# A change to a kernel

A Trainium2 kernel in Tile. Each change is traced through the code before it is run; then its result is given, and at the end why.

## The inputs

From the reference program:

~~~python
kernel_name = 'mk_gnn_ffn_d4_gnn_r8_af9ec4'
~~~

The reference program's inputs, by name, type and shape:

~~~text
x: float32 [384, 512]
src: int32 [6144]
dst: int32 [6144]
L0_gnn_Wv: float32 [512, 512]
L0_gnn_bv: float32 [512]
L0_gnn_Ww: float32 [1024, 1024]
L0_gnn_bw: float32 [1024]
L0_gnn_Wa: float32 [128, 1]
L0_gnn_ba: float32 [1]
L0_gnn_gamma: float32 [512]
L0_gnn_beta: float32 [512]
L1_gnn_W0: float32 [512, 512]
L1_gnn_b0: float32 [512]
L1_gnn_W1: float32 [512, 512]
L1_gnn_b1: float32 [512]
L1_gnn_W2: float32 [512, 512]
L1_gnn_b2: float32 [512]
L1_gnn_gn_weight: float32 [512]
L1_gnn_gn_bias: float32 [512]
L1_gnn_gn_mean_scale: float32 [512]
L1_ffn_w_up: float32 [256, 512]
L1_ffn_w_down: float32 [512, 256]
L2_gnn_W: float32 [512, 512]
L2_gnn_b: float32 [512]
L2_ffn_w_gating: float32 [512, 6]
L2_ffn_gamma: float32 [512]
L2_ffn_w1: float32 [6, 512, 256]
L2_ffn_w2: float32 [6, 256, 512]
L3_gnn_W_self: float32 [512, 512]
L3_gnn_W_neigh: float32 [512, 512]
L3_gnn_bias: float32 [512]
L3_gnn_gamma: float32 [512]
L3_gnn_beta: float32 [512]
L3_ffn_gate_w: float32 [64, 512]
L3_ffn_gate_b: float32 [64]
L3_ffn_w1: float32 [64, 512, 256]
L3_ffn_w3: float32 [64, 512, 256]
L3_ffn_w2: float32 [64, 256, 512]
~~~

## The kernel

This version passes the check below. Parts that the changes do not touch are left out, as marked.

~~~python
from contextlib import ExitStack
import concourse.bass as bass
import concourse.tile as tile
from concourse import mybir
from concourse._compat import with_exitstack
from concourse.ap import dram_disjoint_views
F32 = mybir.dt.float32
F16 = mybir.dt.float16
BF16 = mybir.dt.bfloat16
I32 = mybir.dt.int32
AF = mybir.ActivationFunctionType
OP = mybir.AluOpType
AX = mybir.AxisListType
P = 128
N = 384
NT = N // P
D = 512
KC = D // P
E = 6144
EC = E // P
H0 = 8
HD0 = D // H0
# ... lines 23 to 26 left out
NEG = -1.0e30
W_BUFS = 7
MORE = 4
PLACED = 3
STATIC = 7
SINGLES = 14
HALF = P // 2
FAR = 1.0e6
AHEAD = 4
GQ_BUFS = 8
FETCH = 7
LAG = 2
FILL = D
DIRECT = 2
BLOCKS = [(r,) for r in range(STATIC)]
_twos = [(r, r + 1) for r in range(SINGLES, 64, 2)]
for _r in range(STATIC, SINGLES):
    BLOCKS += _twos[:3] + [(_r,)]
    _twos = _twos[3:]
BLOCKS += _twos
GROUPS = [[(r,) for r in c] for c in (range(4), range(4, STATIC), range(STATIC, 11), range(11, SINGLES))]
_twos = [(r, r + 1) for r in range(SINGLES, 64, 2)]
GROUPS += [_twos[i:i + 5] for i in range(0, len(_twos), 5)]
class WeightStream:
    def __init__(self, loads, slots):
        self.loads, self.slots = loads, slots
        self.tiles, self.taken = [], 0
    def load(self, n=1):
        for _ in range(n):
            self.tiles.append(self.loads[len(self.tiles)]())
    def take(self, n=1, ahead=True):
        first, self.taken = self.taken, self.taken + n
        if ahead:
            self.load(max(0, min(len(self.loads), first + self.slots) - len(self.tiles)))
# ... lines 61 to 68 stand in the diff
                self.last = getattr(self.engine, name)(*args, **kwargs)
            return self.last
        return call
@with_exitstack
def gnn_ffn_kernel(ctx: ExitStack, tc: tile.TileContext, a, out: bass.AP):
    nc = tc.nc
    V, S, G, T = nc.vector, nc.scalar, nc.gpsimd, nc.tensor
    const = ctx.enter_context(tc.tile_pool(name="const", bufs=1))
    wpool = ctx.enter_context(tc.tile_pool(name="weights", bufs=W_BUFS))
    layers = ExitStack()
    act = layers.enter_context(tc.tile_pool(name="act", bufs=2, side="right"))
    rows = layers.enter_context(tc.tile_pool(name="rows", bufs=3, side="right"))
    sm = ctx.enter_context(tc.tile_pool(name="small", bufs=3))
    dram = ctx.enter_context(tc.tile_pool(name="dram", bufs=1, space=bass.MemoryType.DRAM))
    ps = ctx.enter_context(tc.tile_pool(name="ps", bufs=3, space=bass.MemoryType.PSUM))
    pt = ctx.enter_context(tc.tile_pool(name="pt", bufs=2, space=bass.MemoryType.PSUM))
    flip = [0]
    def evacuate(dst, src):
        flip[0] ^= 1
        if flip[0]:
            V.tensor_copy(dst, src)
        else:
            S.copy(dst, src)
    x = const.tile([P, NT, D], F32, name="x")
    for t in range(NT):
        (nc.scalar if t == 1 else nc.sync).dma_start(x[:, t, :], a["x"][t * P:(t + 1) * P, :])
    srci = const.tile([P, EC], I32, name="srci")
    dsti = const.tile([P, EC], I32, name="dsti")
    nc.scalar.dma_start(dsti, a["dst"].rearrange("(p c) -> p c", c=EC))
    nc.scalar.dma_start(srci, a["src"].rearrange("(p c) -> p c", c=EC))
    def load_kn(src, k, n, queue=nc.sync):
        def load():
            w = wpool.tile([P, 4 * D], F32, name="w8")
            v = w.rearrange("p (k n) -> p k n", k=k)
            queue.dma_start(v, src.rearrange("(k p) n -> p k n", p=P))
# ... lines 104 to 107 left out
            w = wpool.tile([P, 4 * D], F32, name="w8")
# ... lines 109 to 121 left out
    def load_expert(j, r):
        def load():
            with tc.issue_after(issued[-1].ins) if issued else ExitStack():
                e = r if r < STATIC else expert_of(order[0], r)
                own = j % (W_BUFS + MORE) < W_BUFS
                w = (wpool if own else more[0]).tile([P, 2, KC, 2 * P], F32, name="w8")
                for i, n in enumerate(("L3_ffn_w1", "L3_ffn_w3")):
                    last = nc.sync.dma_start(w[:, i], a[n][bass.ds(e, 1)].rearrange("o (p k) n -> p (o k) n", p=P))
                got = [w, None]
                second.append((own, e, got))
                while len(second) > (2 if j < E3 - 1 else 0):
                    own, e, to = second.pop(0)
                    to[1] = (late if own else more)[0].tile([P, 2, D], F32, name="w4")
                    last = nc.sync.dma_start(to[1], a["L3_ffn_w2"][bass.ds(e, 1)].rearrange("o (p k) n -> p (o k) n", p=P))
# ... lines 136 to 140 left out
    stream = WeightStream(
# ... lines 142 to 155 left out
    jp = const.tile([P, P], I32, name="jp")
    G.iota(jp, pattern=[[1, P]], base=0, channel_multiplier=-1)
    ident = const.tile([P, P], F32, name="ident")
    known = V.tensor_scalar(ident, jp, 0.0, None, op0=OP.is_equal)
    identb = const.tile([P, P], BF16, name="identb")
    V.tensor_scalar(identb, jp, 0.0, None, op0=OP.is_equal)
    before = const.tile([P, P], F32, name="before")
    V.tensor_scalar(before, jp, 0.0, None, op0=OP.is_lt)
    nodes = const.tile([P, N], F32, name="nodes")
    G.iota(nodes, pattern=[[1, N]], base=0, channel_multiplier=0, allow_small_or_imprecise_dtypes=True)
    down16 = const.tile([P, 16], F32, name="down16")
    G.iota(down16, pattern=[[-1, 16]], base=16, channel_multiplier=0, allow_small_or_imprecise_dtypes=True)
    up16 = const.tile([P, 16], F32, name="up16")
    G.iota(up16, pattern=[[1, 16]], base=0, channel_multiplier=0, allow_small_or_imprecise_dtypes=True)
    first8 = const.tile([P, 8, 8], F32, name="first8")
    G.iota(first8, pattern=[[-1, 8], [1, 8]], base=0, channel_multiplier=0, allow_small_or_imprecise_dtypes=True)
    V.tensor_scalar(first8, first8, 0.0, None, op0=OP.is_lt)
    trib = const.tile([P, P], BF16, name="trib")
    V.tensor_scalar(trib, jp, 0.0, None, op0=OP.is_gt)
    slots = const.tile([P, P], F32, name="slots")
    G.iota(slots, pattern=[[1, P]], base=1, channel_multiplier=0, allow_small_or_imprecise_dtypes=True)
    lane = const.tile([P, 1], F32, name="lane")
    G.iota(lane, pattern=[[0, 1]], base=1, channel_multiplier=1, allow_small_or_imprecise_dtypes=True)
    onesb = const.tile([P, P], BF16, name="onesb")
    V.memset(onesb, 1.0)
    ones = const.tile([P, P], F32, name="ones")
    V.memset(ones, 1.0)
    first_row = const.tile([64, 64], F32, name="first_row")
    V.tensor_scalar(first_row, nodes[:64, :64], -1.0, float(STATIC), op0=OP.mult, op1=OP.add)
    V.tensor_scalar(first_row, first_row, 0.0, 1000.0, op0=OP.max, op1=OP.mult)
    first_col = const.tile([64, 1], F32, name="first_col")
    V.tensor_scalar(first_col, lane[:64, :], -1.0, float(STATIC + 1), op0=OP.mult, op1=OP.add)
    V.tensor_scalar(first_col, first_col, 0.0, 1000.0, op0=OP.max, op1=OP.mult)
    eid = const.tile([64, 1], F32, name="eid")
# ... lines 190 to 195 stand in the diff
        return rooted
    def normalized(src, dst):
        st = sm.tile([P, 6], F32, name="st")
        mv = sm.tile([P, 2], F32, name="mv")
        rs = sm.tile([P, 1], F32, name="rs")
        V.bn_stats(st, src)
        V.bn_aggr(mv, st)
        rsqrt(rs, mv[:, 1:2], bias=eps)
        if dst is None:
            return mv[:, 0:1], rs
        return V.tensor_scalar(dst, src, mv[:, 0:1], rs, op0=OP.subtract, op1=OP.mult)
    def turn(src, xT, t, kc=KC, dt=F32):
        p = pt.tile([P, kc, P], dt, name="tp")
        for k in range(kc):
            T.transpose(p[:, k, :], src[:, k * P:(k + 1) * P], ident if dt == F32 else identb)
        return S.copy(xT[:, :, t * P:(t + 1) * P], p)
    def features(name="xT", kc=KC, dt=F32, pool=act, **kw):
        return pool.tile([P, kc, N], dt, name=name, **kw)
    def rows_tile():
        return act.tile([P, NT, D], F32, name="xn")
    def project(p, xT, t, w, kc=KC, start=True, stop=True):
        for k in range(kc):
            last = T.matmul(p, lhsT=xT[:, k, t * P:(t + 1) * P], rhs=w(k), start=start and k == 0,
                            stop=stop and k == kc - 1)
        return last
    def bc(v, shape, axis):
        return v.unsqueeze(axis).to_broadcast(shape)
    xn, xT = rows_tile(), features()
    with tc.issue_after(known.ins):
        for t in range(NT):
            normed = normalized(x[:, t, :], xn[:, t, :])
            started = turn(xn[:, t, :], xT, t)
    res = xn
    graph = layers.enter_context(tc.tile_pool(name="graph", bufs=1, side="right"))
    AT = graph.tile([P, NT, N], F32, name="AT")
# ... lines 231 to 233 left out
    mats = [dram.tile([N * N, H0], F32, name=f"mat{i}") for i in range(2)]
    attention = ExitStack()
    att = attention.enter_context(tc.tile_pool(name="att", bufs=1))
    vals = att.tile([P, NT, D], F32, name="vals")
    plin = att.tile([P, NT, H0], F32, name="plin")
    with ExitStack() as s1:
# ... lines 240 to 250 left out
        behind = ExitStack()
# ... lines 252 to 256 left out
        V.scalar_tensor_tensor(kidx, srcf, float(N), dstf, op0=OP.mult, op1=OP.add)
# ... lines 258 to 261 left out
        V.tensor_scalar(wa_lin, wa, 0.01, None, op0=OP.mult)
        wa_relu = one.tile([P, 2 * HD0], F32, name="wa_relu")
        V.tensor_scalar(wa_relu, wa, 0.99, None, op0=OP.mult)
# ... lines 265 to 268 left out
        heads = [P, H0, 2 * HD0]
# ... lines 270 to 276 left out
        hot = {}
# ... lines 278 to 288 left out
                pT = pt.tile([P, NT, P], BF16, name="tp")
# ... lines 290 to 294 left out
        for t in range(NT):
            sb = ep.tile([P, EL], F32, name="gq", bufs=GQ_BUFS)
            for cs in halves:
                p = ps.tile([P, D], F32, name="mm")
                shown = project(p, xT, t, lambda k: ww[k // 2][:, k % 2, cs])
# ... lines 300 to 304 left out
        for t in range(NT):
            with tc.issue_after(shown.ins), tc.issue_after(ended.ins):
                sb = ep.tile([P, EW], F32, name="gp", bufs=5)
                pp = wpool.tile([P, 4 * D], F32, name="w8")[:, :3 * D].bitcast(BF16).rearrange(
                    "p (i n) -> p i n", i=3)
                for h, cs in enumerate(halves):
                    p = ps.tile([P, D], F32, name="mm")
                    shown = project(p, xT, t, lambda k: ww[2 + k // 2][:, k % 2, cs])
# ... lines 313 to 325 left out
        with tc.tile_pool(name="pa", bufs=1, space=bass.MemoryType.PSUM) as pa:
            pc = [pa.tile([P, N], F32, name=f"pc{t}") for t in range(NT)]
# ... lines 328 to 342 left out
            sums, counts = {}, []
            def scatter(c):
                return G.indirect_dma_start(out=mats[c % 2],
                                     out_offset=bass.IndirectOffsetOnAxis(ap=kidx[:, c:c + 1], axis=0),
                                     in_=sums.pop(c), in_offset=None)
# ... lines 348 to 352 left out
                    z = [ps.tile([P, D], F32, name="mm") for h in range(2)]
# ... lines 354 to 373 left out
            for c in range(EC):
                behind = ExitStack()
# ... lines 376 to 386 left out
                if c + 1 < EC:
                    multi[c + 1] = multiplied(c + 1)
                    marks.append(counts[-1])
                gp, gq = fetched.pop(c)
                z = multi.pop(c)
                lin = ep.tile([P, H0], F32, name="lin8")
                V.tensor_copy(lin, gq[:, EW:])
                w8 = sums[c] = ep.tile([P, H0], F32, name="w8", bufs=6)
                wide = bc(wa_relu, [P, H0, 2 * HD0], 1)
                if z is None:
                    V.tensor_add(gp, gp, gq[:, :EW])
                    g3 = gp.rearrange("p (h k) -> p h k", h=H0)
                    done = V.scalar_tensor_tensor(g3, g3, 0.0, wide, op0=OP.max, op1=OP.mult)
                else:
                    relu = ep.tile([P, EW], F32, name="relu", bufs=2)
                    g3 = relu.rearrange("p (h k) -> p h k", h=H0)
                    HH = H0 // 2
                    for h in range(2):
                        c8 = slice(h * HH, (h + 1) * HH)
                        done = V.scalar_tensor_tensor(g3[:, c8, :], z[h].rearrange("p (h k) -> p h k", h=HH), 0.0,
                                                      wide[:, c8, :], op0=OP.max, op1=OP.mult)
                for h in range(by_scalar(c)):
                    j = ep.tile([P, 2 * HD0], F32, name="junk", bufs=2)
                    summed = S.activation(j, g3[:, h, :], AF.Identity, accum_out=w8[:, h:h + 1])
                marks.append(summed)
                with tc.issue_after(done.ins):
                    while later:
                        done = later.pop(0)()
                marks.append(done)
                added.append(g3[:, by_scalar(c):, :])
                later.append(lambda c=c, lin=lin: add_linear(c, lin))
                behind.close()
                if c in (4, 12, 20, 28):
                    with tc.issue_after(summed.ins):
                        stream.load()
                        if c == 4:
# ... lines 423 to 616 stand in the diff
    with tc.issue_after(started.ins):
        nc.scalar.dma_start(cols, a["L1_gnn_cols"])
    quant = ExitStack()
    qp = quant.enter_context(tc.tile_pool(name="quant", bufs=2))
    wq = qp.tile([P, 4 * D], BF16, name="wq", bufs=1)
    def ternary():
        w = stream.take()
        p = ps2.tile([P, 2], F32, name="acc")
        T.matmul(p, lhsT=ones, rhs=wscale, start=True, stop=True)
        V.tensor_scalar(wscale, p, 1.0 / (2 * D * P), 1e-5, op0=OP.mult, op1=OP.max)
        winv = sm.tile([P, 2], F32, name="winv")
        V.reciprocal(winv, wscale)
        for i in range(4):
            c = slice(i * D, (i + 1) * D)
            r = qp.tile([P, D], F32, name="rnd")
            V.tensor_scalar(r, w[:, c], winv[:, i // 2:i // 2 + 1], 1.0, op0=OP.mult, op1=OP.min)
# ... lines 633 to 639 stand in the diff
            pw = [ps.tile([P, D], F32, name="mm") for t in range(NT)]
            for k in range(KC):
                for t in range(NT):
# ... lines 643 to 649 stand in the diff
            p = ps2.tile([P, N], F32, name="acc")
            for s in range(NT):
                T.matmul(p, lhsT=xw[:, s, f * P:(f + 1) * P], rhs=SN[:, s, :], start=s == 0, stop=s == NT - 1)
            mean = sm.tile([P, 1], F32, name="mean")
            var = sm.tile([P, 1], F32, name="var")
            S.activation(hT[:, f, :], p, AF.Relu, bias=cols[:, i, f:f + 1], accum_out=mean)
            V.tensor_scalar(mean, mean, cols[:, 5, f:f + 1], 1.0 / N, op0=OP.mult, op1=OP.mult)
            V.tensor_scalar(hT[:, f, :], hT[:, f, :], mean, None, op0=OP.subtract)
            j = qp.tile([P, N], F32, name="sq")
            S.activation(j, hT[:, f, :], AF.Square, accum_out=var)
            rsqrt(var, var, bias=eps, scale=1.0 / N)
            V.tensor_mul(var, var, cols[:, 3, f:f + 1])
            V.tensor_scalar(hT[:, f, :], hT[:, f, :], var, cols[:, 4, f:f + 1], op0=OP.mult, op1=OP.add)
# ... lines 663 to 668 stand in the diff
    upq = wq[:, :2 * D].rearrange("p (k n) -> p k n", k=KC)
    downq = wq[:, 2 * D:].rearrange("p (k n) -> p k n", k=2)
    F1 = 2 * P
    less = const.tile([P, 1], F32, name="less")
    V.memset(less, -MAGIC)
    def quantized(src, q, i):
        big = sm.tile([P, 1], F32, name="big", bufs=6)
        V.tensor_reduce(big, src, AX.X, OP.max, apply_absolute_value=True)
        V.tensor_scalar(big, big, 1e-5, None, op0=OP.max)
        scale = sm.tile([P, 1], F32, name="scale")
        V.reciprocal(scale, big)
        V.tensor_scalar(scale, scale, 127.0, None, op0=OP.mult)
        r = qp.tile(list(src.shape), F32, name="rnd")
        V.tensor_scalar(r, src, scale, MAGIC, op0=OP.mult, op1=OP.add)
        S.activation(q, r, AF.Identity, bias=less)
        V.tensor_scalar(big, big, wscale[:, i:i + 1], 1.0 / 127.0, op0=OP.mult, op1=OP.mult)
        return big
    qT, q1T = features("qT", KC, BF16, qp), features("q1T", 2, BF16, qp)
    xn = rows_tile()
    qs, scales = [], []
    for t in range(NT):
        V.tensor_add(x[:, t, :], x[:, t, :], back[t])
        normalized(x[:, t, :], xn[:, t, :])
        qs.append(qp.tile([P, D], BF16, name="q", bufs=3))
        scales.append(quantized(xn[:, t, :], qs[t], 0))
    ups = []
    for t in range(NT):
        turn(qs[t], qT, t, KC, BF16)
        ups.append(ps2.tile([P, F1], F32, name="acc"))
        project(ups[t], qT, t, lambda k: upq[:, k, :])
    for t in range(NT):
        h1 = qp.tile([P, F1], F32, name="h1")
        V.tensor_scalar(h1, ups[t], scales[t], 127.0, op0=OP.mult, op1=OP.min)
        V.tensor_scalar(h1, h1, 0.0, MAGIC, op0=OP.max, op1=OP.add)
        V.tensor_scalar(h1, h1, MAGIC, None, op0=OP.subtract)
        qs[t] = qp.tile([P, F1], BF16, name="q1", bufs=3)
        scales[t] = quantized(h1, qs[t], 1)
    xn, xT = rows_tile(), features()
    for t in range(NT):
        turn(qs[t], q1T, t, 2, BF16)
        p = ps2.tile([P, D], F32, name="acc")
# ... lines 710 to 716 left out
    scaled = ExitStack()
# ... lines 718 to 723 left out
        p = ps.tile([P, D], F32, name="mm")
# ... lines 725 to 727 left out
    with tc.issue_after(shown.ins):
        gamma = row("L2_ffn_gamma")
    xn, xg = rows_tile(), rows_tile()
    for t in range(NT):
        p = ps2.tile([P, D], F32, name="acc")
# ... lines 733 to 735 left out
        S.activation(r, p, AF.Relu, scale=dis[:, t:t + 1])
# ... lines 737 to 740 left out
    moe = ctx.enter_context(tc.tile_pool(name="moe", bufs=2))
    def experts(xT, load, count, func, weights, weight):
        def hidden(e):
            gate, value, w2 = load()
# ... lines 745 to 747 left out
                p = ps.tile([P, N], F32, name="mm")
# ... lines 749 to 752 left out
                    p = ps.tile([P, N], F32, name="mm")
# ... lines 754 to 759 left out
                p = ps2.tile([P, D], F32, name="acc")
# ... lines 761 to 763 left out
        with tc.tile_pool(name="hidden", bufs=3) as hp:
            waiting = [hidden(0)]
            weights()
            for e in range(1, count):
                waiting.append(hidden(e))
                if e > 1:
                    output(e - 2, *waiting.pop(0))
            for e in (count - 2, count - 1):
                output(e, *waiting.pop(0))
# ... lines 773 to 779 left out
    xT = features()
# ... lines 781 to 791 left out
        p = ps2.tile([E2, N], F32, name="acc")
# ... lines 793 to 796 left out
        p = pt.tile([P, NT, E2], F32, name="tp")
# ... lines 798 to 807 left out
        V.tensor_tensor(comb, pr, bc(g1, sh6, 2), op=OP.is_equal)
        V.tensor_mul(comb, comb, bc(down16[:, :E2], sh6, 1))
        V.tensor_reduce(g2, comb, AX.X, OP.max)
        V.tensor_tensor(comb, comb, bc(g2, sh6, 2), op=OP.is_equal)
# ... lines 812 to 825 left out
    gamma, beta = row("L3_gnn_gamma"), row("L3_gnn_beta")
    b = row("L3_gnn_bias")
    xn, xT = rows_tile(), features()
# ... lines 829 to 833 left out
        p = ps.tile([P, D], F32, name="mm")
# ... lines 835 to 839 left out
    for t in range(NT):
        p = ps2.tile([P, D], F32, name="acc")
# ... lines 842 to 846 left out
        mean, rs = normalized(h, None)
        V.scalar_tensor_tensor(h, h, mean, gamma, op0=OP.subtract, op1=OP.mult)
# ... lines 849 to 852 left out
    xT = gT
# ... lines 854 to 862 left out
        p = ps.tile([P, E3], F32, name="mm")
# ... lines 864 to 882 left out
        V.tensor_scalar(rank, rank, 3.5, None, op0=OP.is_lt)
# ... lines 884 to 892 left out
    plain = T, V, S, G
    T, V, S, G = (InTurn(tc, engine) for engine in plain)
    layers.close()
    more.append(ctx.enter_context(tc.tile_pool(name="more", bufs=MORE, side="right", reuse_waits="tile")))
    stream.slots += MORE
    s3 = ExitStack()
    ex = s3.enter_context(tc.tile_pool(name="experts", bufs=2))
    pickb = moe.tile([P, NT, E3], BF16, name="pickb", bufs=1)
    V.tensor_copy(pickb, pick)
    prow = ps2.tile([E3, E3], F32, name="acc")
    for t in range(NT):
        T.matmul(prow, lhsT=onesb[:, :E3], rhs=pickb[:, t, :], start=t == 0, stop=t == NT - 1)
    pcol = ps2.tile([E3, 1], F32, name="acc")
    for t in range(NT):
        T.matmul(pcol, lhsT=pickb[:, t, :], rhs=onesb[:, 0:1], start=t == 0, stop=t == NT - 1)
    p = ps.tile([P, NT, E3], F32, name="mm")
    T.matmul(p, lhsT=trib, rhs=pickb, start=True, stop=False)
# ... lines 910 to 916 left out
    ahead = moe.tile([E3, E3], F32, name="ahead", bufs=1)
    V.scalar_tensor_tensor(ahead, crow, ccol, before[:E3, :E3], op0=OP.is_equal, op1=OP.mult)
    rankcol = moe.tile([E3, 1], F32, name="rankcol", bufs=1)
    V.scalar_tensor_tensor(ahead, crow, ccol, ahead, op0=OP.is_gt, op1=OP.add, accum_out=rankcol)
# ... lines 921 to 923 left out
    V.scalar_tensor_tensor(place0, p, 1.0, pick, op0=OP.add, op1=OP.mult)
    ordi = moe.tile([1, E3], I32, name="ordi", bufs=1)
    p = ps2.tile([1, E3], F32, name="acc")
    T.matmul(p, lhsT=eid, rhs=perm, start=True, stop=True)
# ... lines 928 to 934 left out
        p = pt.tile([P, KC, P], F32, name="tp")
# ... lines 936 to 951 left out
    for src in (place0, pick):
        p = (pt if src is place0 else ps).tile([E3, N], F32, name="tp" if src is place0 else "mm")
# ... lines 954 to 957 left out
    left = moe.tile([P, NT, E3], F32, name="left", bufs=1)
# ... lines 959 to 976 left out
    def choose(g):
        chosen[g] = []
        for b in GROUPS[g]:
# ... lines 980 to 984 left out
            else:
                src = place0 if b[0] < STATIC else place
# ... lines 987 to 990 left out
        p = ps.tile([P, len(blocks), 2, 6], F32, name="mm")
# ... lines 992 to 996 left out
    def table(g, p):
# ... lines 998 to 1004 left out
        src = ex.tile([P, n], I32, name=f"src{g}", bufs=1)
        dst = ex.tile([P, n], I32, name=f"dst{g}", bufs=1)
# ... lines 1007 to 1012 left out
        V.tensor_scalar(none, num, 0.0, FAR, op0=OP.is_equal, op1=OP.mult)
        V.scalar_tensor_tensor(node, num, -1.0, none, op0=OP.add, op1=OP.add)
        V.tensor_copy(src, node)
        V.scalar_tensor_tensor(none, num, 8.0, none, op0=OP.mult, op1=OP.add)
# ... lines 1017 to 1020 left out
        G.indirect_dma_start(out=rows_of[i % AHEAD], out_offset=None, in_=xnd,
                             in_offset=bass.IndirectOffsetOnAxis(ap=tables[BLOCKS[i]][0], axis=0),
                             bounds_check=N - 1, oob_is_err=False)
    def turned(i):
        p = pt.tile([P, KC, P], F32, name="tp")
# ... lines 1026 to 1034 left out
        p = ps.tile([P, 2, 2 * P], F32, name="mm")
# ... lines 1036 to 1043 left out
        p = pt.tile([P, 2, P], F32, name="tp")
# ... lines 1045 to 1047 left out
        hT = ex.tile([P, 2, P], F32, name="hT")
# ... lines 1049 to 1053 left out
        p = ps.tile([P, D], F32, name="mm") if direct else ps2.tile([P, D], F32, name="acc")
# ... lines 1055 to 1058 left out
        V.tensor_scalar(ye, p, tables[b][2], None, op0=OP.mult)
        if direct:
            return i, ye
        G.indirect_dma_start(out=shares[i % 4], out_offset=bass.IndirectOffsetOnAxis(ap=tables[b][1], axis=0),
                             in_=ye, in_offset=None, bounds_check=8 * N - 1, oob_is_err=False)
# ... lines 1064 to 1066 left out
            sums.extend(ps2.tile([P, D], F32, name="acc") for t in range(NT))
        to = moe.tile([P, N], F32, name="turn", bufs=2)
        V.tensor_scalar(to, nodes, tables[b][3], None, op0=OP.is_equal)
# ... lines 1070 to 1073 left out
    back = []
    def gathered_back(t):
        pool = more[0] if t == 0 else wpool
        parts_ = [(pool.tile([P, 4, D], F32, name="w8"), 4) for _ in range(2)]
# ... lines 1078 to 1093 left out
        for turn, dst in zip(turns, (place, weight)):
            p = ps.tile([P, NT, E3], F32, name="mm")
# ... lines 1096 to 1100 left out
        V.tensor_scalar(hasb, place, 0.5, None, op0=OP.is_gt)
        p = ps2.tile([P, E3], F32, name="acc")
# ... lines 1103 to 1105 left out
        V.scalar_tensor_tensor(most, p, float(N), limit, op0=OP.add, op1=OP.subtract)
# ... lines 1107 to 1109 left out
        turns.append(moe.tile([E3, N], F32, name="turn", bufs=2))
# ... lines 1111 to 1140 left out
        waiting = i, turned_hidden(hid), ws
# ... lines 1142 to 1166 left out
        others = [r[:, j, :] for r, m in others for j in range(m)]
# ... lines 1168 to 1172 left out
    T, V, S, G = plain
# ... lines 1174 to 1178 left out
        V.tensor_tensor(far, place, bc(limit, [P, NT, E3], 1), op=OP.is_gt)
        V.tensor_mul(far, far, weight)
        for r in range(E3):
            w = wpool.tile([P, 4 * D], F32, name="w8")
# ... lines 1183 to 1193 left out
                p = ps.tile([P, N], F32, name="mm")
# ... lines 1195 to 1197 left out
                p = ps.tile([P, N], F32, name="mm")
# ... lines 1199 to 1202 left out
                p = ps2.tile([P, D], F32, name="acc")
# ... lines 1204 to 1231 left out
~~~

## The check

Each version is built for the chip and then run in the instruction-level simulator with its race detector on. The run must end, and the outputs must be finite and agree with the reference within bounds. A version can fail by a data race, a semaphore race, a deadlock, NaN or inf, wrong values, a read of memory that it has not written, or a refusal by the build. The simulator fills memory that was never written with NaN and refuses most reads of bytes that still belong to an earlier tile. Tile gives a tile its slot at its first write; tiles of one tag take their slots in the order in which the code first writes them, while other ready work may be reordered; a deadlock over slots is found when the kernel is built. The race detector takes semaphore waits and drains, with what follows from them, as order. Queue order serves between TensorE's matmuls and transposes, except in the row-tile case below; on another engine it does not order a compute instruction's write after an earlier compute instruction's read, whatever the distance. It also counts as data races, when nothing orders them, two engines on one PSUM bank and 32-partition quadrant, reads included; two matmuls from different row tiles of one tiling mode into one bank and quadrant; and two Pool instructions in which different Q7 cores both read or both write the same 16 partitions, the cores being counted from each operand's start partition. A wait on an engine's compute instruction covers its earlier compute instructions. Most reads of SBUF or PSUM bytes last written under another tensor's name are refused, padding included.

## Change 1, to the kernel above

~~~diff
--- before.py
+++ after.py
@@ -61,8 +61,8 @@
         got = self.tiles[first:first + n]
         return got if n > 1 else got[0]
 class InTurn:
-    def __init__(self, tc, engine):
-        self.tc, self.engine, self.last = tc, engine, None
+    def __init__(self, tc, engine, last=None):
+        self.tc, self.engine, self.last = tc, engine, last
     def __getattr__(self, name):
         def call(*args, **kwargs):
             with self.tc.issue_after(self.last.ins) if self.last is not None else ExitStack():
@@ -190,6 +190,8 @@
     V.tensor_scalar(eid, lane[:64, :], -1.0, None, op0=OP.add)
     eps = const.tile([P, 1], F32, name="eps")
     V.memset(eps, LN_EPS)
+    less_half = const.tile([P, 1], F32, name="less_half")
+    V.memset(less_half, -0.5)
     def rsqrt(dst, src, bias=0.0, scale=1.0):
         rooted = S.activation(dst, src, AF.Sqrt, bias=bias, scale=scale)
         V.reciprocal(dst, dst)
@@ -423,194 +425,327 @@
                             bv = row("L0_gnn_bv")
             done = later.pop()()
             for c in range(EC - LAG, EC):
-                scatter(c)
-            with tc.issue_after(done.ins):
-                for t in range(NT):
-                    counted = V.tensor_copy(AT[:, t, :], pc[t])
+                scattered = scatter(c)
+            plain = T, V, S, G
+            T, V, S, G = (InTurn(tc, *e) for e in zip(plain, (counts[-1], done, summed, scattered)))
+            wv = stream.take(ahead=False)
+            def valued(t):
+                p = pt.tile([P, D], F32, name="tp")
+                project(p, xT, t, lambda k: wv[:, k, :], stop=False)
+                T.matmul(p, lhsT=ones[0:1, :], rhs=bv[0:1, :], start=False, stop=True)
+                return p
+            pv = [valued(0), valued(1)]
+            dis = graph.tile([P, NT], F32, name="dis")
+            for t in range(NT):
+                S.activation(AT[:, t, :], pc[t], AF.Identity, accum_out=dis[:, t:t + 1])
     ps2 = ctx.enter_context(tc.tile_pool(name="ps2", bufs=3, space=bass.MemoryType.PSUM))
-    up_rows = bc(up16, [P, 2, 16], 1)
-    down_rows = bc(down16, [P, 3, 16], 1)
-    def shifted(x, xn):
-        hot = sm.tile([P, 3, 16], F32, name="hot")
-        V.tensor_scalar(hot, xn[:, 64:112].rearrange("p (f k) -> p f k", f=3), 0.5, None, op0=OP.is_gt)
-        V.tensor_mul(hot, hot, down_rows)
-        top = sm.tile([P, 3], F32, name="top")
-        V.tensor_reduce(top, hot, AX.X, OP.max)
-        some = sm.tile([P, 3], F32, name="some")
-        V.tensor_scalar(some, top, 0.5, None, op0=OP.is_gt)
-        V.tensor_scalar(top, top, -1.0, 16.0, op0=OP.mult, op1=OP.add)
-        V.tensor_mul(top, top, some)
-        ints = sm.tile([P, 2], I32, name="ints")
-        V.scalar_tensor_tensor(ints[:, 0:1], top[:, 1:2], 16.0, top[:, 0:1], op0=OP.mult, op1=OP.add)
-        V.tensor_copy(ints[:, 1:2], top[:, 2:3])
-        sh = sm.tile([P, 2], I32, name="sh")
-        V.tensor_tensor(sh[:, 0:1], ints[:, 0:1], ints[:, 1:2], op=OP.logical_shift_left)
-        V.tensor_scalar(sh[:, 0:1], sh[:, 0:1], 255, None, op0=OP.bitwise_and)
-        V.tensor_tensor(sh[:, 1:2], ints[:, 0:1], ints[:, 1:2], op=OP.logical_shift_right)
-        ops = sm.tile([P, 2], F32, name="ops")
-        V.tensor_scalar(ops, xn[:, 39:41], 0.5, None, op0=OP.is_gt)
-        left = sm.tile([P, 1], F32, name="left1")
-        V.tensor_mul(left, ops[:, 0:1], ops[:, 1:2])
-        V.tensor_sub(ops[:, 1:2], ops[:, 1:2], left)
-        V.tensor_scalar(left, xn[:, 0:1], 0.5, None, op0=OP.is_gt)
-        V.tensor_scalar(ops, ops, left, None, op0=OP.mult)
-        shf = sm.tile([P, 2], F32, name="shf")
-        V.tensor_copy(shf, sh)
-        V.tensor_mul(shf, shf, ops)
-        ires = sm.tile([P, 1], I32, name="ires")
-        V.tensor_add(ires, shf[:, 0:1], shf[:, 1:2])
-        inib = sm.tile([P, 2], I32, name="inib")
-        V.tensor_scalar(inib[:, 0:1], ires, 15, None, op0=OP.bitwise_and)
-        V.tensor_scalar(inib[:, 1:2], ires, 4, None, op0=OP.logical_shift_right)
-        nib = sm.tile([P, 2], F32, name="nib")
-        V.tensor_copy(nib, inib)
-        V.tensor_add(left, ops[:, 0:1], ops[:, 1:2])
-        oh = sm.tile([P, 2, 16], F32, name="oh")
-        V.tensor_tensor(oh, up_rows, bc(nib, [P, 2, 16], 2), op=OP.is_equal)
-        V.tensor_scalar(oh, oh, left, 2.0, op0=OP.mult, op1=OP.mult)
-        c = x[:, 128:160]
-        V.tensor_add(c, c, oh.rearrange("p f k -> p (f k)"))
-    behind = ExitStack()
-    behind.enter_context(tc.issue_after(counted.ins))
+    for t, p in enumerate(pv):
+        S.copy(vals[:, t, :], p)
     p = ps2.tile([P, NT], F32, name="acc")
     for t in range(NT):
         for s in range(NT):
-            turned = T.matmul(p[:, t:t + 1], lhsT=AT[:, s, t * P:(t + 1) * P], rhs=ones[:, 0:1], start=s == 0,
-                              stop=s == NT - 1)
+            T.matmul(p[:, t:t + 1], lhsT=AT[:, s, t * P:(t + 1) * P], rhs=ones[:, 0:1], start=s == 0, stop=s == NT - 1)
+    A1 = graph.tile([P, NT, N], F32, name="A1")
+    SN = graph.tile([P, NT, N], F32, name="SN")
+    rdeg = graph.tile([P, N], F32, name="rdeg")
     dcol = graph.tile([P, NT], F32, name="dcol")
+    rcol = graph.tile([P, NT], F32, name="rcol")
+    for t in range(NT):
+        V.tensor_copy(A1[:, t, :], AT[:, t, :])
+        V.tensor_add(A1[:, t, t * P:(t + 1) * P], A1[:, t, t * P:(t + 1) * P], ident)
+    V.tensor_scalar(dis, dis, 1.0, None, op0=OP.add)
     V.tensor_scalar(dcol, p, 1.0, None, op0=OP.add)
-    rcol = graph.tile([P, NT], F32, name="rcol")
     V.tensor_scalar(rcol, p, 1.0, None, op0=OP.max)
     V.reciprocal(rcol, rcol)
-    A1 = graph.tile([P, NT, N], F32, name="A1")
-    SN = graph.tile([P, NT, N], F32, name="SN")
-    dis = graph.tile([P, NT], F32, name="dis")
-    for t in range(NT):
-        V.tensor_copy(A1[:, t, :], AT[:, t, :])
-        V.tensor_add(A1[:, t, t * P:(t + 1) * P], A1[:, t, t * P:(t + 1) * P], ident)
-    V.tensor_reduce(dis, A1, AX.X, OP.add)
-    rsqrt(dcol, dcol)
-    rooted = rsqrt(dis, dis)
-    wv = stream.take(ahead=False)
-    def valued(t):
-        p = pt.tile([P, D], F32, name="tp")
-        project(p, xT, t, lambda k: wv[:, k, :], stop=False)
-        last = T.matmul(p, lhsT=ones[0:1, :], rhs=bv[0:1, :], start=False, stop=True)
-        return last, S.copy(vals[:, t, :], p)
-    def along(col):
+    S.activation(dcol, dcol, AF.Sqrt)
+    S.activation(dis, dis, AF.Sqrt)
+    V.reciprocal(dcol, dcol)
+    V.reciprocal(dis, dis)
+    def along(col, dst):
         p = ps2.tile([P, N], F32, name="acc")
         for t in range(NT):
-            last = T.matmul(p[:, t * P:(t + 1) * P], lhsT=col[:, t:t + 1].to_broadcast([P, P]), rhs=ident, start=True,
-                            stop=True)
-        return p, last
-    with tc.issue_after(turned.ins), tc.issue_after(rooted.ins):
-        first, _ = valued(0)
-    with tc.issue_after(first.ins):
-        dinv, _ = along(dcol)
-        rdeg, last = along(rcol)
-    with tc.issue_after(last.ins):
-        for t in (1, 2):
-            _, copied = valued(t)
-    for t in range(NT):
-        V.scalar_tensor_tensor(SN[:, t, :], A1[:, t, :], dcol[:, t:t + 1], dinv, op0=OP.mult, op1=OP.mult)
-    for t in range(NT):
-        V.tensor_mul(AT[:, t, :], AT[:, t, :], rdeg)
-    behind.close()
+            T.matmul(p[:, t * P:(t + 1) * P], lhsT=col[:, t:t + 1].to_broadcast([P, P]), rhs=ident, start=True,
+                     stop=True)
+        S.copy(dst, p)
     hT = features()
     wscale = sm.tile([P, 2], F32, name="wscale", bufs=1)
     with ExitStack() as s2:
         mp = s2.enter_context(tc.tile_pool(name="mp", bufs=1))
         with tc.issue_after(summed.ins):
             gamma, beta = row("L0_gnn_gamma"), row("L0_gnn_beta")
-        with tc.issue_after(counted.ins):
-            for t in range(NT):
-                V.tensor_add(x[:, t, :], x[:, t, :], beta)
+        spare = act.tile([P, NT, D], F32, name="y", bufs=1)
+        dinv = spare[:, 2, :N]
+        along(dcol, dinv)
+        along(rcol, rdeg)
+        S.copy(vals[:, 2, :], valued(2))
+        wtern = stream.tiles[stream.taken + 1]
+        junk = spare[:, 0:2, :].rearrange("p a d -> p (a d)")
+        for i in range(2):
+            S.activation(junk, wtern[:, i * 2 * D:(i + 1) * 2 * D], AF.Abs, accum_out=wscale[:, i:i + 1])
+        for t in range(NT):
+            V.tensor_add(x[:, t, :], x[:, t, :], beta)
+        for t in range(NT):
+            V.tensor_mul(SN[:, t, :], A1[:, t, :], dinv)
         J = N // 2
         PAIRS = H0 // 2
-        read, turned_y = [], []
-        def scored(t):
-            m = mp.tile([P, H0, N], F32, name="m", bufs=2)
-            for half in range(2):
-                c = slice(half * J, (half + 1) * J)
-                m0, m1 = (mp.tile([P, J, H0], F32, name=f"m{i}", bufs=2) for i in range(2))
-                for v, mat in zip((m0, m1), mats):
-                    loaded = nc.sync.dma_start(v, mat[t * P * N:(t + 1) * P * N, :].rearrange("(p j) h -> p j h", j=N)[:, c, :])
-                V.tensor_max(m[:, :, c].rearrange("p h j -> p j h"), m0, m1)
-            mx = sm.tile([P, H0], F32, name="mx")
-            V.tensor_reduce(mx, m, AX.X, OP.max)
-            V.tensor_scalar(mx, mx, NEG / 10, None, op0=OP.max)
-            V.tensor_add(mx, mx, plin[:, t, :])
-            V.tensor_sub(mx, plin[:, t, :], mx)
-            den = sm.tile([P, H0], F32, name="den")
-            read.append(loaded)
-            def exped(h):
-                S.activation(m[:, h, :], m[:, h, :], AF.Exp, bias=mx[:, h:h + 1], accum_out=den[:, h:h + 1])
-            py = ps2.tile([P, PAIRS, P], F32, name="acc")
-            exped(0)
-            exped(1)
+        cut = [slice(half * J, (half + 1) * J) for half in range(2)]
+        m, others, es = {}, {}, {}
+        mx2 = [mp.tile([P, 2, H0], F32, name="mx2", bufs=3) for t in range(NT)]
+        mx = [mp.tile([P, H0], F32, name="mx", bufs=3) for t in range(NT)]
+        den = [mp.tile([P, H0], F32, name="den", bufs=3) for t in range(NT)]
+        read = []
+        def loaded(t, half):
+            if half == 0:
+                m[t] = mp.tile([P, N, H0], F32, name="m", bufs=3)
+            others[t, half] = mp.tile([P, J, H0], F32, name="m1", bufs=2)
+            for v, mat in zip((m[t][:, cut[half], :], others[t, half]), mats):
+                read.append(nc.sync.dma_start(
+                    v, mat[t * P * N:(t + 1) * P * N, :].rearrange("(p j) h -> p j h", j=N)[:, cut[half], :]))
+        def joined(t, half):
+            c = m[t][:, cut[half], :]
+            V.tensor_tensor(c, c, others.pop((t, half)), op=OP.max)
+            V.tensor_reduce(mx2[t][:, half, :], c.rearrange("p j h -> p h j"), AX.X, OP.max)
+        def offset(t):
+            V.scalar_tensor_tensor(mx[t], mx2[t][:, 0, :], NEG / 10, mx2[t][:, 1, :], op0=OP.max, op1=OP.max)
+            V.tensor_add(mx[t], mx[t], plin[:, t, :])
+            V.tensor_sub(mx[t], plin[:, t, :], mx[t])
+        def exped(t, h):
+            e = es[t, h] = mp.tile([P, N], F32, name="e", bufs=4)
+            S.activation(e, m[t][:, :, h], AF.Exp, bias=mx[t][:, h:h + 1], accum_out=den[t][:, h:h + 1])
+        ets = {}
+        def turned_scores(t, i):
+            for h in (2 * i, 2 * i + 1):
+                p = pt.tile([P, NT, P], F32, name="tp") if i % 2 else ps.tile([P, NT, P], F32, name="mm")
+                e = es.pop((t, h))
+                for j in range(NT):
+                    T.transpose(p[:, j, :], e[:, j * P:(j + 1) * P], ident)
+                ets[t, h] = p
+        def copied(t, i):
+            for h in (2 * i, 2 * i + 1):
+                et = mp.tile([P, NT, P], F32, name="et", bufs=4)
+                S.copy(et, ets[t, h])
+                ets[t, h] = et
+        def times_values(t, i):
+            if i == 0:
+                summed_[t] = ps2.tile([P, PAIRS, P], F32, name="acc")
+            for j in range(NT):
+                for o in range(2):
+                    h = 2 * i + o
+                    T.matmul(summed_[t][o * HD0:(o + 1) * HD0, i, :], lhsT=vals[:, j, h * HD0:(h + 1) * HD0],
+                             rhs=ets[t, h][:, j, :], start=j == 0, stop=j == NT - 1)
+        def heads(t):
+            for h in range(4):
+                exped(t, h)
+                if h == 1:
+                    turned_scores(t, 0)
+                    yield
+            turned_scores(t, 1)
+            yield
             for i in range(PAIRS):
-                ets = []
-                for h in (2 * i, 2 * i + 1):
-                    p = pt.tile([P, NT, P], F32, name="tp")
-                    for j in range(NT):
-                        T.transpose(p[:, j, :], m[:, h, j * P:(j + 1) * P], ident)
-                    et = mp.tile([P, NT, P], F32, name="et", bufs=4)
-                    if h + 2 < H0:
-                        exped(h + 2)
-                    S.copy(et, p)
-                    ets.append(et)
-                for j in range(NT):
-                    for o, et in enumerate(ets):
-                        h = 2 * i + o
-                        T.matmul(py[o * HD0:(o + 1) * HD0, i, :], lhsT=vals[:, j, h * HD0:(h + 1) * HD0],
-                                 rhs=et[:, j, :], start=j == 0, stop=j == NT - 1)
-            yT = mp.tile([P, PAIRS, P], F32, name="yT")
-            turned_y.append(S.copy(yT, py))
+                copied(t, i)
+                if i + 2 < PAIRS:
+                    exped(t, 2 * i + 4)
+                    exped(t, 2 * i + 5)
+                times_values(t, i)
+                if i + 2 < PAIRS:
+                    turned_scores(t, i + 2)
+                yield
+        summed_ = {}
+        def turned_back(t):
             p = ps.tile([P, D], F32, name="mm")
             for i in range(PAIRS):
-                T.transpose(p[:, i * P:(i + 1) * P], yT[:, i, :], ident)
-            V.tensor_scalar(den, den, 1e-30, None, op0=OP.max)
-            V.reciprocal(den, den)
-            return p, den
-        wtern = stream.tiles[stream.taken + 1]
-        with tc.issue_after(copied.ins):
-            for i in range(2):
-                weighed = S.activation(mp.tile([P, 2 * D], F32, name="abs"), wtern[:, i * 2 * D:(i + 1) * 2 * D], AF.Abs,
-                             accum_out=wscale[:, i:i + 1])
-        def finished(t, py, den):
-            y = mp.tile([P, D], F32, name="yt")
-            V.tensor_mul(y.rearrange("p (h d) -> p h d", h=H0),
-                         py.rearrange("p (h d) -> p h d", h=H0), bc(den, [P, H0, HD0], 2))
-            lo = mp.tile([P, D], F32, name="lo")
-            S.activation(lo, y, AF.Relu, scale=-1.0)
+                T.transpose(p[:, i * P:(i + 1) * P], yTs[t][:, i, :], ident)
+            yield
+            y = ys[t] = mp.tile([P, D], F32, name="yt", bufs=2)
+            V.tensor_scalar(den[t], den[t], 1e-30, None, op0=OP.max)
+            V.reciprocal(den[t], den[t])
+            V.tensor_mul(y.rearrange("p (h d) -> p h d", h=H0), p.rearrange("p (h d) -> p h d", h=H0),
+                         bc(den[t], [P, H0, HD0], 2))
+        ys, los = {}, {}
+        def elu(t):
+            lo = los[t] = mp.tile([P, D], F32, name="lo", bufs=2)
+            S.activation(lo, ys[t], AF.Relu, scale=-1.0)
             S.activation(lo, lo, AF.Exp, scale=-1.0)
+        def stats(src):
+            st = mp.tile([P, 6], F32, name="st1", bufs=6)
+            mv = mp.tile([P, 2], F32, name="mv1", bufs=6)
+            V.bn_stats(st, src)
+            V.bn_aggr(mv, st)
+            return mv
+        def rooted(mv):
+            rs = mp.tile([P, 1], F32, name="rs1", bufs=6)
+            G.tensor_tensor(rs, mv[:, 1:2], eps, op=OP.add)
+            G.tensor_tensor(rs, rs, less_half, op=OP.pow)
+            return rs
+        def residual(t):
+            y = ys[t]
             V.scalar_tensor_tensor(y, y, 0.0, res[:, t, :], op0=OP.max, op1=OP.add)
-            V.scalar_tensor_tensor(y, lo, -1.0, y, op0=OP.add, op1=OP.add)
-            mean, rs = normalized(y, None)
-            V.scalar_tensor_tensor(y, y, mean, gamma, op0=OP.subtract, op1=OP.mult)
+            yield
+            V.scalar_tensor_tensor(y, los[t], -1.0, y, op0=OP.add, op1=OP.add)
+            yield
+            mvs[t] = stats(y)
+        mvs = {}
+        def scaled(t, rs):
+            y = ys[t]
+            V.scalar_tensor_tensor(y, y, mvs[t][:, 0:1], gamma, op0=OP.subtract, op1=OP.mult)
+            yield
             V.scalar_tensor_tensor(x[:, t, :], y, rs, x[:, t, :], op0=OP.mult, op1=OP.add)
-            normalized(x[:, t, :], lo)
-            V.tensor_add(x[:, t, :], x[:, t, :], lo)
-            shifted(x[:, t, :], lo)
-            xn = mp.tile([P, D], F32, name="xnt")
-            normalized(x[:, t, :], xn)
-            return xn
+            yield
+            mvs[t] = stats(x[:, t, :])
+        def normed(t, rs, lo):
+            mean = mvs[t][:, 0:1]
+            V.tensor_scalar(lo, x[:, t, 0:112], mean, rs, op0=OP.subtract, op1=OP.mult)
+            off = mp.tile([P, 2], F32, name="off", bufs=3)
+            V.scalar_tensor_tensor(off[:, 0:1], mean, -1.0, rs, op0=OP.mult, op1=OP.mult)
+            V.tensor_scalar(off[:, 1:2], rs, 1.0, None, op0=OP.add)
+            S.activation(x[:, t, :], x[:, t, :], AF.Identity, bias=off[:, 0:1], scale=off[:, 1:2])
+        def shifted(t0, n, xn):
+            hot = mp.tile([P, 3 * n, 16], F32, name=f"hot{n}", bufs=1)
+            V.tensor_scalar(hot.rearrange("p (g f) k -> p g (f k)", g=n), xn[:, :, 64:112], 0.5, None, op0=OP.is_gt)
+            ops = mp.tile([P, n, 2], F32, name=f"ops{n}", bufs=1)
+            V.tensor_scalar(ops, xn[:, :, 39:41], 0.5, None, op0=OP.is_gt)
+            V.tensor_mul(hot, hot, bc(down16, [P, 3 * n, 16], 1))
+            V.tensor_tensor(ops[:, :, 1:2], ops[:, :, 1:2], ops[:, :, 0:1], op=OP.is_gt)
+            yield
+            top = mp.tile([P, 3 * n], F32, name=f"top{n}", bufs=1)
+            V.tensor_reduce(top, hot, AX.X, OP.max)
+            mark = mp.tile([P, n, 1], F32, name=f"mark{n}", bufs=1)
+            V.tensor_scalar(mark, xn[:, :, 0:1], 0.5, None, op0=OP.is_gt)
+            ints = mp.tile([P, n, 3], I32, name=f"ints{n}", bufs=1)
+            V.tensor_scalar(ints.rearrange("p g f -> p (g f)"), top, -1.0, 16.0, op0=OP.mult, op1=OP.add)
+            V.tensor_mul(ops, ops, mark.to_broadcast([P, n, 2]))
+            V.tensor_scalar(ints, ints, 15, None, op0=OP.bitwise_and)
+            yield
+            V.tensor_add(mark, ops[:, :, 0:1], ops[:, :, 1:2])
+            value = mp.tile([P, n, 1], I32, name=f"value{n}", bufs=1)
+            V.scalar_tensor_tensor(value, ints[:, :, 1:2], 16.0, ints[:, :, 0:1], op0=OP.mult, op1=OP.add)
+            sh = mp.tile([P, n, 2], I32, name=f"sh{n}", bufs=1)
+            V.tensor_tensor(sh[:, :, 0:1], value, ints[:, :, 2:3], op=OP.logical_shift_left)
+            V.tensor_tensor(sh[:, :, 1:2], value, ints[:, :, 2:3], op=OP.logical_shift_right)
+            V.tensor_scalar(sh[:, :, 0:1], sh[:, :, 0:1], 255, None, op0=OP.bitwise_and)
+            yield
+            shf = mp.tile([P, n, 2], F32, name=f"shf{n}", bufs=1)
+            V.tensor_mul(shf, sh, ops)
+            ires = mp.tile([P, n, 1], I32, name=f"ires{n}", bufs=1)
+            V.tensor_add(ires, shf[:, :, 0:1], shf[:, :, 1:2])
+            inib = mp.tile([P, 2 * n], I32, name=f"inib{n}", bufs=1)
+            nibs = inib.rearrange("p (g f) -> p g f", f=2)
+            V.tensor_scalar(nibs[:, :, 0:1], ires, 15, None, op0=OP.bitwise_and)
+            V.tensor_scalar(nibs[:, :, 1:2], ires, 4, None, op0=OP.logical_shift_right)
+            yield
+            oh = mp.tile([P, 2 * n, 16], F32, name=f"oh{n}", bufs=1)
+            V.tensor_tensor(oh, bc(up16, [P, 2 * n, 16], 1), bc(inib, [P, 2 * n, 16], 2), op=OP.is_equal)
+            o = oh.rearrange("p (g f) k -> p g (f k)", g=n)
+            V.scalar_tensor_tensor(o, o, 2.0, mark.to_broadcast([P, n, 32]), op0=OP.mult, op1=OP.mult)
+            c = x[:, t0:t0 + n, 128:160]
+            V.tensor_add(c, c, o)
         pw0 = []
-        def begun(t, xn):
+        xw0 = act.tile([P, NT, D], F32, name="y", bufs=1)
+        def begun(t, mv, rs):
+            xn = mp.tile([P, D], F32, name="lo", bufs=2)
+            V.tensor_scalar(xn, x[:, t, :], mv[:, 0:1], rs, op0=OP.subtract, op1=OP.mult)
             turn(xn, hT, t)
             p = ps.tile([P, D], F32, name="mm")
             project(p, hT, t, lambda k: w0[:, k, :])
             pw0.append(p)
-        with tc.issue_after(weighed.ins):
-            soft = [scored(0), scored(1)]
-        xn0 = finished(0, *soft[0])
-        soft.append(scored(2))
-        shown = turned_y[-1]
+        def begun_kept(t):
+            if t == 1:
+                S.activation(xw0[:, t, :], pw0[t], AF.Identity, scale=dcol[:, t:t + 1])
+            else:
+                V.tensor_scalar(xw0[:, t, :], pw0[t], dcol[:, t:t + 1], None, op0=OP.mult)
+        def every(g):
+            for _ in g:
+                pass
+        def at(t):
+            S.copy(yT_(t), summed_[t])
+            back = turned_back(t)
+            yield
+            every(back)
+            yield
+            elu(t)
+            yield
+            every(residual(t))
+            rs = rooted(mvs[t])
+            yield
+            every(scaled(t, rs))
+            rs = rooted(mvs[t])
+            yield
+            ls = mp.tile([P, 1, 112], F32, name="ls", bufs=2)
+            normed(t, rs, ls[:, 0, :])
+            yield
+            every(shifted(t, 1, ls))
+            mv = stats(x[:, t, :])
+            rs = rooted(mv)
+            yield
+            begun(t, mv, rs)
+            yield
+            begun_kept(t)
+            yield
+        def steps(g, n=1):
+            for _ in range(n):
+                next(g)
+        yTs = {}
+        def yT_(t):
+            yTs[t] = mp.tile([P, PAIRS, P], F32, name="yT")
+            return yTs[t]
+        for t in range(NT):
+            for half in range(2):
+                loaded(t, half)
+                if t == 0:
+                    joined(0, half)
+            if t == 0:
+                offset(0)
         with tc.issue_after(read[-1].ins):
             w0 = stream.take()
-        begun(0, xn0)
+        every(heads(0))
         for t in (1, 2):
-            begun(t, finished(t, *soft[t]))
+            for half in range(2):
+                joined(t, half)
+            offset(t)
+        hd1, at0 = heads(1), at(0)
+        steps(hd1)
+        steps(at0)
+        steps(hd1)
+        steps(at0)
+        steps(hd1)
+        steps(at0)
+        steps(hd1)
+        steps(at0)
+        every(hd1)
+        hd2, at1 = heads(2), at(1)
+        steps(hd2)
+        steps(at1)
+        steps(hd2)
+        steps(at0)
+        steps(at1)
+        steps(at0)
+        steps(hd2)
+        steps(at1)
+        steps(at0)
+        steps(hd2)
+        steps(at1)
+        steps(at0)
+        steps(at1)
+        steps(hd2)
+        steps(at1)
+        steps(hd2)
+        shown = S.last
+        at2 = at(2)
+        steps(at2)
+        steps(at1)
+        steps(at2)
+        steps(at0)
+        steps(at2)
+        steps(at1)
+        steps(at2)
+        steps(at2)
+        steps(at1)
+        steps(at2)
+        steps(at2)
+        steps(at2)
+        steps(at2)
+        counted = V.last
+        T, V, S, G = plain
     attention.close()
     late.append(ctx.enter_context(tc.tile_pool(name="late", bufs=7)))
     cols = const.tile([P, 6, KC], F32, name="cols")
@@ -633,7 +768,7 @@
             V.tensor_scalar(r, r, -1.0, MAGIC, op0=OP.max, op1=OP.add)
             V.tensor_scalar(wq[:, c], r, MAGIC, None, op0=OP.subtract)
     for i in range(3):
-        xw = act.tile([P, NT, D], F32, name="y", bufs=1)
+        xw = act.tile([P, NT, D], F32, name="y", bufs=1) if i > 0 else xw0
         pw = pw0
         if i > 0:
             w = stream.take()
@@ -643,7 +778,10 @@
                     T.matmul(pw[t], lhsT=hT[:, k, t * P:(t + 1) * P], rhs=w[:, k, :], start=k == 0,
                              stop=k == KC - 1)
         for t in range(NT):
-            evacuate(xw[:, t, :], pw[t])
+            if i > 0 and t == 1:
+                S.activation(xw[:, t, :], pw[t], AF.Identity, scale=dcol[:, t:t + 1])
+            elif i > 0:
+                V.tensor_scalar(xw[:, t, :], pw[t], dcol[:, t:t + 1], None, op0=OP.mult)
         hT = features()
         back = [ps.tile([P, D], F32, name="mm") for t in range(NT)] if i == 2 else None
         for f in range(KC):
@@ -663,6 +801,8 @@
         if i == 0:
             with tc.issue_after(counted.ins):
                 ternary()
+                for t in range(NT):
+                    V.tensor_mul(AT[:, t, :], AT[:, t, :], rdeg)
     for f in range(KC):
         for t in range(NT):
             T.transpose(back[t][:, f * P:(f + 1) * P], hT[:, f, t * P:(t + 1) * P], ident)
~~~

### Trace

1. The hunks, in order.
 - `InTurn` gains `last=None`, a starting instruction for its chain.
 - `less_half` is a new const [128,1] tile, memset to -0.5.
 - The large hunk rebinds T, V, S, G to `InTurn` from the end of the edge loop until `T, V, S, G = plain`. It moves two of the three value projections before the counts' evacuation and makes `dis` an accumulator output. It drops `dcol` from SN, keeps `rdeg` in SBUF, and replaces `scored`/`finished` by the generators `heads(t)` and `at(t)`, stepped by hand. Among the tags touched: `tp` (pool pt, 2 slots), `mm` (ps, 3), `acc` (ps2, 3), `y` (act, 1), and `m`, `m1`, `e`, `et`, `yT`, `yt`, `lo` in `mp`.
 - `xw` is `xw0` for i = 0.
 - For i > 0, evacuation scales by `dcol`.
 - `AT *= rdeg` moves after `ternary()`.

2. `InTurn` start. `zip(plain, (counts[-1], done, summed, scattered))` gives one earlier instruction per engine, and `scatter` returns the Pool DMA. From then on every call through T, V, S or G runs under `issue_after(self.last.ins)`, so each engine's instructions issued this way form one chain in program order. `turn` and `project` read T and S from the enclosing function, so they join the chains too.

3. Degrees. Old `dis` was the row sum of A1, that is AT's row sum plus 1. The new one is `accum_out=dis[:, t:t + 1]` over `pc[t]`, then `V.tensor_scalar(dis, dis, 1.0, ...)`. These are equal. `SN` loses `dcol[s]`, and row s of `xw` gains it, in `begun_kept` for i = 0 and in the evacuation for i = 1, 2. The product summed over s is unchanged.

4. Does the new bit arithmetic agree with the old? `is_gt(ops1, ops0)` on 0/1 values is ops1 minus ops0·ops1. 16 − top masked by 15 sends top = 0 (16) to 0, as `some` did. `tensor_mul(shf, sh, ops)` mixes I32 and F32; the Trainium skill, on the Vector engine's operands, has integer operands converted to fp32, and all values are far below 2^24. `off` gives x·(rs+1) − mean·rs, which is x plus its normalization. Values hold.

5. Pool arithmetic: `G.tensor_tensor(rs, mv[:, 1:2], eps, op=OP.add)`, then `OP.pow` with `less_half`. All operands are [128,1] in SBUF starting at partition 0, so each core works on its own 16 partitions, and PSUM is not involved. The Trainium skill does not say whether `pow` is accepted there.

6. Tag `y`, one slot: `spare` is written by `along(dcol, dinv)` and the Abs junk, and last read by the three `V.tensor_mul(SN[:, t, :], A1[:, t, :], dinv)`. `xw0` is first written in `begun_kept(0)`, much later in the V chain. Every accessor of `spare` is earlier in the text, so the slot comes free.

7. Generators, counted. `heads(t)` yields 6 times: s1 after `turned_scores(t, 0)`, s2 after `turned_scores(t, 1)`, then s3 to s6 for i = 0..3. s3 ends with `turned_scores(t, 2)` and s4 with `turned_scores(t, 3)`. `at(t)` yields 9 times: copy, back, elu, residual, scaled, normed, shifted (7), `begun` (8), `begun_kept` (9). The step lists give at0 4 + 4 + 1 = 9, at1 6 + 3 = 9, at2 9, hd2 6. No `next` runs off an end.

8. Tag `mm`, three slots. heads(0) takes #1–4, hd1 takes #5, #6, `turned_back(0)` #7, hd1 #8, #9; hd2 s1 takes #10, #11, `turned_back(1)` #12, hd2 s3 #13, #14. `begun(0)` takes #15 in a slot left by #10 to #12, all already read: #10 and #11 by `copied(2, 0)`, #12 by the multiply in `turned_back(1)`. `turned_back(2)` takes #16 over #13, `begun(1)` #17 over #14, both copied by then. `begun(2)` takes #18 over #15 or #16, read in at0's step 9 and at2's step 2. Each predecessor is read earlier in the text.

9. Tag `tp`, two slots. `pv` uses both; `valued(2)` reuses the first after `S.copy(vals[:, t, :], p)`. In heads(0) `turned_scores(0, 1)` takes both, `copied(0, 1)` reads them, `turned_scores(0, 3)` takes both, `copied(0, 3)` reads them. heads(1) runs the same way, and at0's steps 1–4 take no `tp`. So far every reuse follows its reads.

10. Middle trip: does `begun(0)` find a `tp` slot? After `hd2, at1 = heads(2), at(1)` the order is hd2 s1, at1 1, hd2 s2, at0 5, at1 2, at0 6, hd2 s3, at1 3, at0 7, hd2 s4, at1 4, at0 8. hd2 s4 is i = 1: `copied(2, 1)` frees both slots, and then `turned_scores(2, 3)` runs `pt.tile(...) if i % 2` for h = 6 and h = 7, filling both again. Their only reader is `copied(2, 3)`, in s6.

11. at0 8 is `begun(0)`: `turn(xn, hT, t)` does `p = pt.tile([P, kc, P], dt, name="tp")` and four transposes, a third tile with both slots held. It needs the h = 6 tile released, hence `S.copy(et, ets[t, h])` of `copied(2, 3)`. Could that copy be issued first? `turn` itself ends in `return S.copy(xT[:, :, t * P:(t + 1) * P], p)`, which stands earlier in S's chain. `InTurn` makes the later copy follow it through `issue_after`.

12. The cycle: the transpose of `begun(0)` waits for the slot; the slot waits for `copied(2, 3)`; that waits, through S's chain, for the hT copy; the hT copy waits for the transpose. `tp` tiles take slots in the order of first writes, so another slot is not available, and the pool has `bufs=2`. Nothing in the printed code breaks it.

13. Remaining places. `e` (4) and `et` (4) are read before their fourth successor. `begun(1)` and `begun(2)` stand after s6, so their `tp` tiles are free. `mp` grows by several KiB; the total cannot be formed from the printed lines.

14. Forecast: a deadlock over the `tp` slots, certain on every schedule because the chains leave no reordering, and found when the kernel is built. A refusal of space or of the Pool `pow` might come earlier, but no printed line supports either.

Verdict before the run: it deadlocks (chance of passing: 4 in 100).

### Result

The version deadlocked.

~~~text
DeadlockException: Deadlock detected!
Tile w8_3515 (needed by I-3516, InstDMACopy from kernel.py::111) is waiting for a slot of tag 'w8' (without tag= or offset=, a tile's tag is its name) of pool 'weights' (bufs=7); all of that tag's slots are held by w8_1116, w8_1505, w8_1896, w8_2879, w8_2881, w8_2883, w8_2886.
Tile tp_3252 (needed by I-3253, InstMatmult from kernel.py::69) is waiting for a slot of tag 'tp' (without tag= or offset=, a tile's tag is its name) of pool 'pt' (bufs=2); all of that tag's slots are held by tp_3233, tp_3237.
If the tiles on a line above must be live at the same time, raise bufs= for their tag or give some of them another tag.
  line 1368, in kernel: with tile.TileContext(nc) as tc:
~~~

## Trying a fix

Steps 10 to 12: `tp_3233` and `tp_3237` are the h = 6 and h = 7 tiles, `tp_3252` is `begun(0)`'s. The line for `w8_3515` likely follows, since its slot waits on `w0`'s readers. `begun(0)` has to stand after `copied(2, 3)`; no other `begun` needs moving.

~~~diff
--- before.py
+++ after.py
@@ -725,5 +725,4 @@
         steps(hd2)
         steps(at1)
-        steps(at0)
         steps(at1)
         steps(hd2)
@@ -731,4 +730,5 @@
         steps(hd2)
         shown = S.last
+        steps(at0)
         at2 = at(2)
         steps(at2)
~~~

After the sixth step of `hd2` both `tp` slots are read, so `begun(0)` can fill one. The counts stay 9, 9, 9 and 6. The `mm` order is unchanged: its tile is still the next after #14 and is read in `begun_kept(0)` before `begun(2)`. In `lo` its predecessor is read in `residual(0)`. What could still show is a fault the deadlock hid: Pool's `pow`, or left-out users of `SN`. Chance of passing: 72 in 100.

The patched version passed the check.

The run confirms that the later `steps(at0)` ends the deadlock, with no fault behind it that the check finds; the patched version was not run on a chip. The patch cures the fault. It moves `begun(0)` behind `hd2`'s last two steps, and the rest of the change stays. "has to stand after `copied(2, 3)`" is too strong: between `copied(2, 1)` and `turned_scores(2, 3)` both `tp` slots are free too, though an added yield there is untested. The reading of the `w8` line rests partly on left-out lines.

## Why change 1 failed

A tile's first write must not need a slot whose releasing read is itself held, through a chain, behind an instruction that depends on that write. The rule comes from `bufs=2`, from `InTurn` and from the message. Before the change, `begun(0, xn0)` stood after `soft.append(scored(2))`, so the copies that read the score tiles came first, and `InTurn` did not chain these engines here.

On a chip. The build stops while the instructions are being ordered, so no program exists and nothing reaches a chip.

The trace in hindsight. Steps 10 to 12 decided it, and they hold: the stepping order, the two slots refilled by h = 6 and h = 7, and the S chain that blocks their release. Recounting gives the same figures for steps 7 and 8: `heads` yields 6 times, `at` 9, at0 runs 4 + 4 + 1, at1 6 + 3, and `mm` reaches #18. The message's `tp` line matches; the `w8` line was not foreseen, and it is likely only a follow-on.

The patched version keeps the Pool `pow` of step 5 and the pools of step 13, which settles both doubts of step 14 for the build and the simulator.

To carry over. When a change pins each engine to program order and interleaves generators by hand, list every tag's first writes and releasing accesses in that order. A first write that needs a slot whose releasing access stands later on a chained engine, behind an instruction that depends on that write, is a deadlock.
